# Extra TensorE keep-warm matmuls around the attention-to-FFN hand-over, and a new scratch column range for all keep-warm writes

A Trainium2 kernel in raw Bass, reviewed for correctness before it was run.

## The reference

~~~python
import numpy as np
import jax
import jax.numpy as jnp
def _softmax(x, axis=-1):
    return jax.nn.softmax(x, axis=axis)
def _gelu(x):
    return jax.nn.gelu(x, approximate=True)
def _silu(x):
    return jax.nn.silu(x)
def _sigmoid(x):
    return jax.nn.sigmoid(x)
def _layernorm(x, axis=-1, eps=1e-05):
    m = jnp.mean(x, axis=axis, keepdims=True)
    v = jnp.var(x, axis=axis, keepdims=True)
    return (x - m) / jnp.sqrt(v + eps)
def _scatter_add(tgt, idx, src, axis=0):
    return tgt.at[idx].add(src)
def _segment_sum(src, seg, n):
    return jax.ops.segment_sum(src, seg, n)
kernel_name = 'mk_xattn_ffn_d1_seqx_r8_db400c'
def setup_inputs(seed: int=0):
    np.random.seed(seed)
    _w = jnp.asarray
    def _rec_inputs():
        import jax
        import jax.numpy as jnp
        _rk = jax.random.key(seed)
        x = 7.22e-05 + 1 * jax.random.normal(jax.random.fold_in(_rk, 1), (4, 256, 256), jnp.float32)
        _lenS = 256 - jax.random.randint(jax.random.fold_in(_rk, 7), (4,), 0, max(1, 256 // 4) + 1, jnp.int32)
        _lenS2 = 256 - jax.random.randint(jax.random.fold_in(_rk, 8), (4,), 0, max(1, 256 // 4) + 1, jnp.int32)
        _ctx_1024P = jax.random.normal(jax.random.fold_in(_rk, 11), (4, 16, 128), jnp.float32)
        _ctx_1024c = jax.random.dirichlet(jax.random.fold_in(_rk, 511), 0.3 * jnp.ones((16,), jnp.float32), (4, 256))
        _ctx_1024t = jnp.einsum('bsk,bkd->bsd', _ctx_1024c, _ctx_1024P)
        _ctx_1024t = _ctx_1024t * jax.lax.rsqrt(jnp.mean(jnp.square(_ctx_1024t)) + 1e-12) * 0.953939
        ctx_1024 = 2.81802e-05 + 1.00001 * (_ctx_1024t + 0.3 * jax.random.normal(jax.random.fold_in(_rk, 611), (4, 256, 128), jnp.float32))
        return (x, ctx_1024)
    x, ctx_1024 = _rec_inputs()
    def _L0_xattn_setup():
        import jax, jax.numpy as jnp
        import numpy as np
        key = jax.random.key(seed)
        ks = jax.random.split(key, 6)
        B, L, N, C, D = (8, 64, 256, 128, 128)
        return {'teacher_logits': jax.random.normal(ks[0], (B, L, N), dtype=jnp.float32), 'teacher_features': jax.random.normal(ks[1], (B, N, C), dtype=jnp.float32), 'Wq': jax.random.normal(ks[2], (D, C), dtype=jnp.float32) * (1.0 / np.sqrt(C)), 'bq': jnp.zeros((D,), dtype=jnp.float32), 'Wk': jax.random.normal(ks[3], (D, C), dtype=jnp.float32) * (1.0 / np.sqrt(C)), 'bk': jnp.zeros((D,), dtype=jnp.float32)}
    _L0_xattn_all = _L0_xattn_setup()
    _L0_xattn_in = {k: v for k, v in _L0_xattn_all.items() if k in ('Wq', 'bq', 'Wk', 'bk')}
    del _L0_xattn_all
    def _L0_ffn_setup():
        import jax, jax.numpy as jnp
        import numpy as np
        D_MODEL = 256
        HIDDEN = 4 * D_MODEL
        B, S = (2, 512)
        def bit_linear(x, w, b):
            gamma_x = jnp.clip(jnp.max(jnp.abs(x), axis=-1, keepdims=True), 1e-05, None)
            scale_x = 127.0 / gamma_x
            x_dq = jnp.clip(jnp.round(x * scale_x), -128.0, 127.0) / scale_x
            x_ste = x + jax.lax.stop_gradient(x_dq - x)
            gamma_w = jnp.clip(jnp.mean(jnp.abs(w)), 1e-05, None)
            w_dq = jnp.clip(jnp.round(w / gamma_w), -1.0, 1.0) * gamma_w
            w_ste = w + jax.lax.stop_gradient(w_dq - w)
            return jnp.einsum('bsd,hd->bsh', x_ste, w_ste) + b
        key = jax.random.key(seed)
        ks = jax.random.split(key, 7)
        std = 0.02
        return {'x': jax.random.normal(ks[0], (B, S, D_MODEL), dtype=jnp.float32), 'gate_w': jax.random.normal(ks[1], (HIDDEN, D_MODEL), dtype=jnp.float32) * std, 'gate_b': jnp.zeros((HIDDEN,), dtype=jnp.float32), 'val_w': jax.random.normal(ks[2], (HIDDEN, D_MODEL), dtype=jnp.float32) * std, 'val_b': jnp.zeros((HIDDEN,), dtype=jnp.float32), 'out_w': jax.random.normal(ks[3], (D_MODEL, HIDDEN), dtype=jnp.float32) * std, 'out_b': jnp.zeros((D_MODEL,), dtype=jnp.float32)}
    _L0_ffn_all = _L0_ffn_setup()
    _L0_ffn_in = {k: v for k, v in _L0_ffn_all.items() if k in ('gate_w', 'gate_b', 'val_w', 'val_b', 'out_w', 'out_b')}
    del _L0_ffn_all
    return {'x': x, 'ctx_1024': ctx_1024, 'L0_xattn_Wq': _L0_xattn_in['Wq'], 'L0_xattn_bq': _L0_xattn_in['bq'], 'L0_xattn_Wk': _L0_xattn_in['Wk'], 'L0_xattn_bk': _L0_xattn_in['bk'], 'L0_ffn_gate_w': _L0_ffn_in['gate_w'], 'L0_ffn_gate_b': _L0_ffn_in['gate_b'], 'L0_ffn_val_w': _L0_ffn_in['val_w'], 'L0_ffn_val_b': _L0_ffn_in['val_b'], 'L0_ffn_out_w': _L0_ffn_in['out_w'], 'L0_ffn_out_b': _L0_ffn_in['out_b']}
def reference(x, ctx_1024, L0_xattn_Wq, L0_xattn_bq, L0_xattn_Wk, L0_xattn_bk, L0_ffn_gate_w, L0_ffn_gate_b, L0_ffn_val_w, L0_ffn_val_b, L0_ffn_out_w, L0_ffn_out_b):
    import jax
    import jax.numpy as jnp
    def _L0_xattn_ref(teacher_logits, teacher_features, Wq, bq, Wk, bk):
        import jax, jax.numpy as jnp
        import numpy as np
        query = jnp.einsum('bnc,dc->bnd', teacher_features, Wq) + bq
        key = jnp.einsum('bnc,dc->bnd', teacher_features, Wk) + bk
        energy = jnp.einsum('bnd,bmd->bnm', query, key)
        attention = jax.nn.softmax(energy, axis=-1)
        x_m = jnp.einsum('bln,bmn->blm', teacher_logits, attention)
        return x_m
    def _L0_ffn_ref(x, gate_w, gate_b, val_w, val_b, out_w, out_b):
        import jax, jax.numpy as jnp
        import numpy as np
        D_MODEL = 256
        HIDDEN = 4 * D_MODEL
        B, S = (2, 512)
        def bit_linear(x, w, b):
            gamma_x = jnp.clip(jnp.max(jnp.abs(x), axis=-1, keepdims=True), 1e-05, None)
            scale_x = 127.0 / gamma_x
            x_dq = jnp.clip(jnp.round(x * scale_x), -128.0, 127.0) / scale_x
            x_ste = x + jax.lax.stop_gradient(x_dq - x)
            gamma_w = jnp.clip(jnp.mean(jnp.abs(w)), 1e-05, None)
            w_dq = jnp.clip(jnp.round(w / gamma_w), -1.0, 1.0) * gamma_w
            w_ste = w + jax.lax.stop_gradient(w_dq - w)
            return jnp.einsum('bsd,hd->bsh', x_ste, w_ste) + b
        gate = jax.nn.silu(bit_linear(x, gate_w, gate_b))
        val = bit_linear(x, val_w, val_b)
        return bit_linear(gate * val, out_w, out_b)
    x = x + _L0_xattn_ref(_layernorm(x, axis=-1), ctx_1024, L0_xattn_Wq, L0_xattn_bq, L0_xattn_Wk, L0_xattn_bk)
    x = x + _L0_ffn_ref(_layernorm(x, axis=-1), L0_ffn_gate_w, L0_ffn_gate_b, L0_ffn_val_w, L0_ffn_val_b, L0_ffn_out_w, L0_ffn_out_b)
    return x
_drawn_inputs = setup_inputs
def setup_inputs(seed=0):
    import zlib
    import numpy as np
    out = dict(_drawn_inputs(seed))
    spreads = {'L0_xattn_bq': (0.0, 0.1),
     'L0_xattn_bk': (0.0, 2.0),
     'L0_ffn_gate_b': (0.0, 0.8),
     'L0_ffn_val_b': (0.0, 0.8),
     'L0_ffn_out_b': (0.0, 0.339)}
    factors = {'L0_ffn_gate_w': 6.306, 'L0_ffn_val_w': 5.962, 'L0_ffn_out_w': 5.443}
    for name, (base, spread) in spreads.items():
        noise = np.random.default_rng([zlib.crc32(name.encode()), seed]).standard_normal(out[name].shape)
        drawn = base * np.exp(spread * noise) if base else spread * noise
        out[name] = jnp.asarray(drawn.astype(out[name].dtype))
    for name, factor in factors.items():
        out[name] = (out[name] * factor).astype(out[name].dtype)
    return out
~~~

## The kernel before

This version passed the check below.

Parts that the change does not touch are left out, as marked.

~~~python
from contextlib import ExitStack
import concourse.bass as bass
from concourse import mybir
ALU = mybir.AluOpType
ACT = mybir.ActivationFunctionType
AX = mybir.AxisListType
F32 = mybir.dt.float32
BF16 = mybir.dt.bfloat16
F16 = mybir.dt.float16
I16 = mybir.dt.int16
P = 128
MAGIC = 12582912.0
SHIFT = 1536.0
MAGIC_H = MAGIC + 0x6600
QMAX = 127.0
LN_EPS = 1e-5
GAMMA_MIN = 1e-5
CMIN = GAMMA_MIN * LN_EPS ** 0.5
def xattn_ffn(nc, x_tok, x_T, ctx_T, wqk, w_gate, w_val, w_out, b_hidden, b_out, out):
    T, D = x_tok.shape[1], x_tok.shape[2]
    B, NK, S = x_T.shape[1], x_T.shape[2], x_T.shape[3]
    DH = (wqk.shape[1] - 2) // 2
    HID = w_gate.shape[2]
    TB = T // B
    KD = D // P
    KH = HID // P
    HC = HID // 2
    NCH = 2 * HID // HC
    NPART = 3
    KB = NPART * NPART
    WN = KD * HID
    HALF = WN // 2
    assert D == S == 256 and HC == 512 and NCH == 4 and KH * D == WN
    S_RING, P_RING, T_RING = 3, 5, 3
    EARLY = 5
    LATE = 5
    LAST = T - 1
    WARM = 12
    ctx = ExitStack()
    with ctx:
        def sb(name, shape, dt=F32):
            return ctx.enter_context(nc.sbuf_tensor(name, shape, dt))
        def sem(name):
            return ctx.enter_context(nc.semaphore(name))
# ... lines 45 to 47 left out
        wqk_sb = sb("wqk_sb", [P, 2 * DH + 2])
        w_sb = [sb(f"w_{n}", [P, WN]) for n in ("gate", "val", "out")]
        w_int = sb("w_int", [P, 3, 2, HALF], I16)
        w_ter = [sb(f"ter_{n}", [P, WN], BF16) for n in ("gate", "val", "out")]
        abs_junk = sb("abs_junk", [P, 2, HALF], BF16)
        bh_sb = sb("bh_sb", [NCH, HC])
# ... lines 54 to 60 left out
        ones = sb("ones", [P, P])
        warm = sb("warm", [P, 2 * P], BF16)
        table_junk = sb("table_junk", [P, 2])
        magic_h = sb("magic_h", [P, 1])
# ... lines 65 to 107 left out
        psG = ctx.enter_context(nc.psum_tensor("psG", [P, HID], F32))
        psV = ctx.enter_context(nc.psum_tensor("psV", [P, HID], F32))
        psT = ctx.enter_context(nc.psum_tensor("psT", [P, 2, HID], BF16))
        psO = ctx.enter_context(nc.psum_tensor("psO", [P, 2 * D], F32))
        psH = ctx.enter_context(nc.psum_tensor("psH", [P, 2 * D], F32))
        quarter = [psG[:, 0:HC], psG[:, HC:HID], psV[:, 0:HC], psV[:, HC:HID]]
        ps_q = [quarter[2 * (b % 2)][:, 0:S] for b in range(B)]
        ps_k = [quarter[2 * (b % 2) + 1][:, 0:S] for b in range(B)]
        ps_e = [psT[:, b % 2, :].bitcast(F32) for b in range(B)]
        ps_att = [psO[:], psH[:], psO[:], psH[:]]
        ps_y = [[quarter[0][:, 0:D], quarter[1][:, 0:D]], [quarter[2][:, 0:D], quarter[3][:, 0:D]],
                [ps_e[0][:, 0:D], ps_e[1][:, 0:D]], [psO[:, 0:D], psO[:, D:2 * D]]]
        ps_hT = psH[:, 0:128].bitcast(F16)
        ps_rT = psH[:, 128:256].bitcast(BF16)
        ALT = 5
# ... lines 123 to 125 left out
        l_ctx = [sem(f"l_ctx{i}") for i in range(3)]
        l_w = [[sem(f"l_w{n}{z}") for z in range(2)] for n in ("gate", "val", "out")]
        l_x = [sem(f"l_x{i}") for i in range(B)]
        l_xt = [sem(f"l_xt{i}") for i in range(B)]
# ... lines 130 to 148 left out
        abs_done, wsum_done, gw_done, rgw_done = (sem(n) for n in ("abs_done", "wsum_done", "gw_done", "rgw_done"))
        int_done = [[sem(f"int_done_{w}{z}") for z in range(2)] for w in ("gate", "val", "out")]
        ter_done = sem("ter_done")
        gate_done, val_done, sil_done, prod_done, pmax_done = (sem(n) for n in (
# ... lines 153 to 314 left out
        def _(dve):
            nc.vector.memset(warm[:], 1.0).then_inc(c_warm, 1)
            nc.vector.memset(ones[:], 1.0).then_inc(c_ones, 1)
            nc.vector.memset(magic_h[:], MAGIC_H).then_inc(c_magic_h, 1)
# ... lines 319 to 328 left out
            def row_max(b):
                dve.wait_ge(e_done, b + 1)
                nc.vector.tensor_reduce(nmax[:, b, :], ps_e[b].rearrange("p (m n) -> p m n", m=TB),
                                        AX.X, ALU.max, negate=True).then_inc(max_done, 1)
            def invert_sum(b):
                dve.wait_ge(exp_done, TB * (b + 1))
# ... lines 335 to 351 left out
            def h_max(b):
                a, e = b * TB, (b + 1) * TB
                for t in range(a, e):
                    dve.wait_ge(centre_done[t], 1)
                nc.vector.tensor_reduce(cmax[:, a:e], h[:, a:e, :], AX.X, ALU.max,
                                        apply_absolute_value=True).then_inc(cmax_done, 1)
            def scale_h(b):
                a, e = b * TB, (b + 1) * TB
                dve.wait_ge(cmax_done, b + 1)
                nc.vector.tensor_scalar(hstep[:, a:e], cmax[:, a:e], CMIN, 1.0 / QMAX, ALU.max,
                                        ALU.mult).then_inc(hstep_done, 1)
                dve.wait_ge(hstep_done, b + 1)
                nc.vector.reciprocal(qs[:, a:e], hstep[:, a:e]).then_inc(qs_done, 1)
            def scales_h(b):
                a, e = b * TB, (b + 1) * TB
                dve.wait_ge(gam_done, b + 1)
                dve.wait_ge(gw_done, 2)
                nc.vector.scalar_tensor_tensor(s_gv[:, a:e, :], gam[:, a:e].unsqueeze(2).to_broadcast([P, TB, 2]),
                                               -1.0, gw[:, 0:2].unsqueeze(1).to_broadcast([P, TB, 2]),
                                               ALU.mult, ALU.mult).then_inc(sgv_done, 1)
                dve.wait_ge(sgv_done, b + 1)
                nc.vector.reciprocal(r_gv[:, a:e, :], s_gv[:, a:e, :]).then_inc(rgv_done, 1)
            def inverse_parts(b):
                a, e = b * TB, (b + 1) * TB
                dve.wait_ge(rgv_done, b + 1)
                if b == 0:
                    dve.wait_ge(c_rcols, 1)
                cols = r_cols[:, a:e, :].rearrange("p t (w q c) -> p t w q c", w=2, c=32)
                whole = r_gv[:, a:e, :].unsqueeze(3).to_broadcast([P, TB, 2, 2 * NPART])
                rest = r_rest[:, a:e]
                part = [cols[:, :, :, :, NPART * i:NPART * (i + 1)] for i in range(NPART)]
                nc.vector.tensor_copy(part[0], whole).then_inc(r_step[b], 1)
                dve.wait_ge(r_step[b], 1)
                nc.vector.tensor_tensor(rest, whole, part[0], ALU.subtract).then_inc(r_step[b], 1)
                dve.wait_ge(r_step[b], 2)
                nc.vector.tensor_copy(part[1], rest).then_inc(r_step[b], 1)
                dve.wait_ge(r_step[b], 3)
                nc.vector.tensor_tensor(rest, rest, part[1], ALU.subtract).then_inc(r_step[b], 1)
                dve.wait_ge(r_step[b], 4)
                nc.vector.tensor_copy(part[2], rest).then_inc(r_step[b], 1)
                nc.vector.tensor_scalar(gmin[:, a:e], r_gv[:, a:e, 1], -GAMMA_MIN, 1.0 / QMAX, ALU.mult,
                                        ALU.mult).then_inc(r_step[b], 1)
            def gamma_w(w):
                dve.wait_ge(wsum_done, w + 1)
                nc.vector.tensor_scalar(gw[:, w:w + 1], ps_ws[w], 1.0 / (P * WN), GAMMA_MIN,
                                        ALU.mult, ALU.max).then_inc(gw_done, 1)
            def scales_w(w):
                dve.wait_ge(gw_done, w + 1)
                nc.vector.reciprocal(rgw[:, w:w + 1], gw[:, w:w + 1]).then_inc(rgw_done, 1)
            def clip(w, z):
                dve.wait_ge(int_done[w][z], 1)
                nc.vector.tensor_scalar(w_ter[w][:, z * HALF:(z + 1) * HALF], w_int[:, w, z, :], 1.0, -1.0,
                                        ALU.min, ALU.max).then_inc(ter_done, 1)
            def times_value(t):
                dve.wait_ge(sil_done, t + 1)
                dve.wait_ge(val_done, t + 1)
                if t >= P_RING:
                    dve.wait_ge(pT_ps, t - P_RING + 1)
                nc.vector.tensor_tensor(prod[:, t % P_RING, :], psV[:], sil[:, t % S_RING, :],
                                        ALU.mult).then_inc(prod_done, 1)
            def times_value_half(i):
                dve.wait_ge(sil_done, T)
                dve.wait_ge(val_half[i], 1)
                dve.wait_ge(pT_ps, LAST - P_RING + 1)
                half = slice(i * HC, (i + 1) * HC)
                nc.vector.tensor_tensor(prod[:, LAST % P_RING, half], psV[:, half], sil[:, LAST % S_RING, half],
                                        ALU.mult).then_inc(prod_done, 1)
            def p_max(t):
                dve.wait_ge(prod_done, t + 1 if t < LAST else T + 1)
                nc.vector.tensor_reduce(pmax[:, t:t + 1], prod[:, t % P_RING, :], AX.X, ALU.max,
                                        apply_absolute_value=True).then_inc(pmax_done, 1)
            def gamma_p(t):
                dve.wait_ge(pmax_done, t + 1)
                dve.wait_ge(r_step[t // TB], 6)
                nc.vector.tensor_scalar(pgam[:, t:t + 1], pmax[:, t:t + 1], 1.0 / QMAX, gmin[:, t:t + 1],
                                        ALU.mult, ALU.max).then_inc(pgam_done, 1)
            def invert_gamma_p(t):
                dve.wait_ge(pgam_done, t + 1)
                nc.vector.reciprocal(pqs[:, t:t + 1], pgam[:, t:t + 1]).then_inc(pqs_done, 1)
            def add_residual(t):
                dve.wait_ge(o_done, t + 1)
                dve.wait_ge(zb_done, t + 1)
                dve.wait_ge(so_done, t + 1)
                nc.vector.scalar_tensor_tensor(res[:, t, :], ps_o[t], s_o[:, t:t + 1], res[:, t, :],
                                               ALU.mult, ALU.add).then_inc(res_done[t], 1)
            def p_round_half(i):
                dve.wait_ge(pqs_done, LAST + 1)
                part = prod[:, LAST % P_RING, i * HC:(i + 1) * HC]
                nc.vector.tensor_scalar(part, part, pqs[:, LAST:LAST + 1], MAGIC_H, ALU.mult,
                                        ALU.add).then_inc(round_half[i], 1)
            def p_copy_half(i):
                dve.wait_ge(pT_ps_half[i], 1)
                dve.wait_ge(o_done, LAST - T_RING + 1)
                nc.vector.tensor_scalar(pT[:, LAST % T_RING, i * HC:(i + 1) * HC],
                                        psT_h[1 - i][:, i * HC:(i + 1) * HC], SHIFT, None,
                                        ALU.subtract).then_inc(pT_sb_half[i], 1)
            row_max(0); row_max(1); invert_sum(0); normalise(0); stats_x(0, 2); stats_x(2, 4); invert_sum(1);
            row_max(2); normalise(1); row_max(3); add_x(0); invert_sum(2); stats_x2(0); add_x(1); mean_x2(0);
            stats_x2(1); gamma_w(0); mean_x2(1); stats_x(4, 6); invert_sum(3); scales_w(0); h_max(0);
            stats_x(6, 8); scale_h(0); add_x(2); add_x(3); stats_x2(2); stats_x2(3); mean_x2(2); gamma_w(1);
            mean_x2(3); scales_h(0); scales_w(1); inverse_parts(0); h_max(1); add_x(4); add_x(5); clip(0, 0);
            clip(0, 1); scale_h(1); clip(1, 0); clip(1, 1); scales_h(1); add_x(6); add_x(7); stats_x2(4);
            stats_x2(5); stats_x2(6); mean_x2(4); stats_x2(7); mean_x2(5); mean_x2(6); mean_x2(7);
            times_value(0); h_max(2); h_max(3); scale_h(2); scale_h(3); scales_h(2); times_value(1); p_max(0);
            scales_h(3); times_value(2); gamma_p(0); p_max(1); invert_gamma_p(0); times_value(3); gamma_p(1);
            gamma_w(2); invert_gamma_p(1); scales_w(2); p_max(2); times_value(4); clip(2, 0); gamma_p(2);
            clip(2, 1); invert_gamma_p(2); p_max(3); gamma_p(3); times_value(5); invert_gamma_p(3); p_max(4);
            p_max(5); gamma_p(4); gamma_p(5); times_value(6); invert_gamma_p(4); p_max(6); invert_gamma_p(5);
            gamma_p(6); invert_gamma_p(6); times_value_half(0); times_value_half(1); p_max(7); gamma_p(7);
            invert_gamma_p(7); p_round_half(1); add_residual(5); p_copy_half(1); add_residual(6);
            add_residual(7)
        @block.scalar
        def _(act):
            act.dma_start(wqk_sb[:], wqk).then_inc(l_wqk, 16)
            act.dma_start(bh_sb[:], b_hidden).then_inc(l_bh, 16)
            act.wait_ge(c_ones, 1)
            nc.scalar.activation(table_junk[:, 0:1], ones[:, 0:1], ACT.Exp)
            def q_out(b):
                act.wait_ge(q_ps, b + 1)
                nc.scalar.activation(qT[:, b * S:(b + 1) * S], ps_q[b], ACT.Identity,
                                     bias=wqk_sb[:, 2 * DH:2 * DH + 1]).then_inc(q_sb, 1)
            def k_out(b):
                act.wait_ge(k_ps, b + 1)
                nc.scalar.activation(kT[:, b * S:(b + 1) * S], ps_k[b], ACT.Identity,
                                     bias=wqk_sb[:, 2 * DH + 1:2 * DH + 2]).then_inc(k_sb, 1)
            def exps(b):
                act.wait_ge(max_done, b + 1)
                for m in range(TB):
                    nc.scalar.activation(prob[:, b, m, :], ps_e[b][:, m * S:(m + 1) * S], ACT.Exp,
                                         bias=nmax[:, b, m:m + 1],
                                         accum_out=esum[:, b, m:m + 1]).then_inc(exp_done, 1)
            def centre_x2(t):
                act.wait_ge(mv2_done, t + 1)
                nc.scalar.activation(h[:, t, :], x2[:, t, :], ACT.Identity, bias=mv2[:, t, 0:1],
                                     scale=-1.0).then_inc(centre_done[t], 1)
            def abs_sum(w, z):
                act.wait_ge(l_w[w][z], 16)
                if w:
                    act.wait_ge(abs_done, 2 * w + z - 1)
                nc.scalar.activation(abs_junk[:, z, :], w_sb[w][:, z * HALF:(z + 1) * HALF], ACT.Abs,
                                     accum_out=asum[:, w, z:z + 1]).then_inc(abs_done, 1)
            def to_int(w, z):
                act.wait_ge(rgw_done, w + 1)
                nc.scalar.activation(w_int[:, w, z, :], w_sb[w][:, z * HALF:(z + 1) * HALF], ACT.Copy,
                                     scale=rgw[:, w:w + 1]).then_inc(int_done[w][z], 1)
            def att_copy(b):
                act.wait_ge(att_ps, b + 1)
                nc.scalar.copy(attT[:, b].rearrange("p k m -> p (k m)"), ps_att[b]).then_inc(att_sb, 1)
            def h_copy(t):
                act.wait_ge(c_magic_h, 2)
                act.wait_ge(hT_ps, t + 1)
                if t % TB == 0:
                    nc.scalar.copy(rT[:, t:t + TB].rearrange("p t m -> p (t m)"), ps_rT).then_inc(rT_sb, 1)
                nc.scalar.activation(hT[:, t].rearrange("p k m -> p (k m)"), ps_hT, ACT.Identity,
                                     bias=unshift[:]).then_inc(hT_sb, 1)
            def load_silu():
                act.wait_ge(c_ones, 1)
                nc.scalar.activation(table_junk[:, 1:2], ones[:, 0:1], ACT.Silu)
            def silu(t):
                act.wait_ge(gate_done, t + 1)
                act.wait_ge(sgv_done, t // TB + 1)
                if t >= S_RING:
                    act.wait_ge(prod_done, t - S_RING + 1)
                nc.scalar.activation(sil[:, t % S_RING, :], psG[:], ACT.Silu,
                                     scale=s_gv[:, t, 0:1]).then_inc(sil_done, 1)
            def p_copy(t):
                act.wait_ge(c_magic_h, 2)
                act.wait_ge(pT_ps, t + 1)
                if t >= T_RING:
                    act.wait_ge(o_done, t - T_RING + 1)
                nc.scalar.activation(pT[:, t % T_RING, :], psT_h[t % 2], ACT.Identity,
                                     bias=unshift[:]).then_inc(pT_sb[t], 1)
            def scale_product(t):
                act.wait_ge(o_done, t + 1)
                act.wait_ge(so_done, t + 1)
                act.wait_ge(nmr1_done, 1)
                nc.scalar.activation(o_early[:, t % EARLY, :], ps_o[t], ACT.Identity, bias=nmr1[:, t:t + 1],
                                     scale=s_o[:, t:t + 1]).then_inc(o_read, 1)
            def p_round_half(i):
                act.wait_ge(pqs_done, LAST + 1)
                part = prod[:, LAST % P_RING, i * HC:(i + 1) * HC]
                nc.scalar.activation(part, part, ACT.Identity, bias=magic_h[:],
                                     scale=pqs[:, LAST:LAST + 1]).then_inc(round_half[i], 1)
            def p_copy_half(i):
                act.wait_ge(pT_ps_half[i], 1)
                act.wait_ge(o_done, LAST - T_RING + 1)
                nc.scalar.activation(pT[:, LAST % T_RING, i * HC:(i + 1) * HC],
                                     psT_h[1 - i][:, i * HC:(i + 1) * HC], ACT.Identity,
                                     bias=unshift[:]).then_inc(pT_sb_half[i], 1)
            k_out(0); q_out(0); k_out(1); q_out(1); q_out(2); exps(0); k_out(2); k_out(3); exps(1); q_out(3);
            att_copy(0); abs_sum(0, 0); exps(2); abs_sum(0, 1); exps(3); centre_x2(0); centre_x2(1);
            att_copy(1); att_copy(2); abs_sum(1, 0); abs_sum(1, 1); to_int(0, 0); centre_x2(2); centre_x2(3);
            att_copy(3); to_int(1, 0); h_copy(0); abs_sum(2, 0); load_silu(); silu(0); h_copy(1); centre_x2(4);
            centre_x2(5); centre_x2(6); centre_x2(7); h_copy(2); silu(1); abs_sum(2, 1); h_copy(3); silu(2);
            h_copy(4); silu(3); h_copy(5); silu(4); to_int(2, 0); h_copy(6); p_copy(0); silu(5);
            scale_product(0); h_copy(7); p_copy(1); silu(6); p_copy(2); scale_product(1); p_copy(3); silu(7);
            scale_product(2); p_copy(4); p_copy(5); scale_product(3); p_copy(6); p_round_half(0);
            scale_product(4); p_copy_half(0)
        @block.tensor
        def _(pe):
            def keep_warm(n, bank):
                for _ in range(n):
                    nc.tensor.matmul(bank[:, 0:2 * P], warm[:, 0:P], warm[:], start=True, stop=True)
            pe.wait_ge(c_warm, 1)
            keep_warm(WARM, ps_e[0])
            def project(b, w, ps, out_sem, done):
                pe.wait_ge(l_wqk, 16)
                pe.wait_ge(l_ctx[min(b, 2)], 16)
                if b >= 2:
                    pe.wait_ge(out_sem, b - 1)
                nc.tensor.matmul(ps[b], wqk_sb[:, w * DH:(w + 1) * DH], ctx_sb[:, b * S:(b + 1) * S],
                                 start=True, stop=True).then_inc(done, 1)
            def project_q(b):
                project(b, 0, ps_q, q_sb, q_ps)
            def project_k(b):
                project(b, 1, ps_k, k_sb, k_ps)
            def energy(b):
                pe.wait_ge(q_sb, b + 1)
                pe.wait_ge(k_sb, b + 1)
                if b >= 2:
                    pe.wait_ge(exp_done, TB * (b - 1))
                for m in range(TB):
                    mm = nc.tensor.matmul(ps_e[b][:, m * S:(m + 1) * S],
                                          qT[:, b * S + m * P:b * S + (m + 1) * P], kT[:, b * S:(b + 1) * S],
                                          start=True, stop=True)
                mm.then_inc(e_done, 1)
            def att_transpose(b):
                pe.wait_ge(c_id, 2)
                if b >= 2:
                    pe.wait_ge(att_sb, b - 1)
                elif b == 1:
                    pe.wait_ge(gw_done, 1)
                pe.wait_ge(norm_done[b], TB)
                for k in range(NK):
                    for m in range(TB):
                        mm = nc.tensor.transpose(ps_att[b][:, k * S + m * P:k * S + (m + 1) * P],
                                                 prob[:, b, m, k * P:(k + 1) * P], ident[:])
                mm.then_inc(att_ps, 1)
            def apply_att(b):
                pe.wait_ge(att_sb, b + 1)
                pe.wait_ge(l_xt[b], 16)
                if b == 0:
                    pe.wait_ge(q_sb, B)
                elif b == 1:
                    pe.wait_ge(k_sb, B)
                elif b == 2:
                    pe.wait_ge(exp_done, TB * B)
                for i in range(TB):
                    for k in range(NK):
                        mm = nc.tensor.matmul(ps_y[b][i], xt_sb[:, b, k, i * P:(i + 1) * P], attT[:, b, k, :],
                                              start=(k == 0), stop=(k == NK - 1))
                    if b < 3 or i == TB - 1:
                        mm.then_inc(y_done, 1 if b < 3 else TB)
            def weight_sum(w):
                pe.wait_ge(c_ones, 1)
                pe.wait_ge(abs_done, 2 * w + 2)
                if w == 1:
                    pe.wait_ge(x2_done, 2 * TB)
                elif w == 2:
                    pe.wait_ge(x2_done, T)
                for z in range(2):
                    mm = nc.tensor.matmul(ps_ws[w], ones[:], asum[:, w, z:z + 1], start=(z == 0), stop=(z == 1))
                mm.then_inc(wsum_done, 1)
            def h_transpose(t):
                pe.wait_ge(c_id, 3)
                pe.wait_ge(h_round_done, t + 1)
                if t:
                    pe.wait_ge(hT_sb, t)
                else:
                    pe.wait_ge(att_sb, B)
                for k in range(KD):
                    mm = nc.tensor.transpose(ps_hT[:, k * P:(k + 1) * P], h_h[:, t, k * P:(k + 1) * P], ident_h[:])
                if t % TB == 0:
                    pe.wait_ge(r_step[t // TB], 5)
                    for i in range(TB):
                        mm = nc.tensor.transpose(ps_rT[:, i * P:(i + 1) * P], r_cols[:, t + i, :], ident16[:])
                mm.then_inc(hT_ps, 1)
            def gate(t):
                pe.wait_ge(hT_sb, t + 1)
                if t == 0:
                    pe.wait_ge(x2_done, TB)
                else:
                    pe.wait_ge(sil_done, t)
                for k in range(KD):
                    if t == 0:
                        pe.wait_ge(ter_done, 1 + k)
                    for c in range(2):
                        nc.tensor.matmul(psG[:, c * HC:(c + 1) * HC], hT[:, t, k, :],
                                         w_ter[0][:, k * HID + c * HC:k * HID + (c + 1) * HC],
                                         start=(k == 0), stop=False)
            def biases(t):
                pe.wait_ge(rT_sb, t // TB + 1)
                if t == 0:
                    pe.wait_ge(l_rows, 16 * KB)
                for g in range(NCH):
                    if g == 2 and t == 0:
                        pe.wait_ge(x2_done, 2 * TB)
                        pe.wait_ge(gw_done, 2)
                    elif g == 2:
                        pe.wait_ge(prod_done, t)
                    mm = nc.tensor.matmul((psG, psV)[g // 2][:, g % 2 * HC:(g % 2 + 1) * HC],
                                          rT[32 * g:32 * g + KB, t, :], bias_rows[32 * g:32 * g + KB, :],
                                          start=(g >= 2), stop=(g < 2), tile_position=(32 * g, 0))
                    if g == 1:
                        mm.then_inc(gate_done, 1)
            def value(t):
                if t < LAST:
                    for k in range(KD):
                        if t == 0:
                            pe.wait_ge(ter_done, 3 + k)
                        for c in range(2):
                            mm = nc.tensor.matmul(psV[:, c * HC:(c + 1) * HC], hT[:, t, k, :],
                                                  w_ter[1][:, k * HID + c * HC:k * HID + (c + 1) * HC],
                                                  start=False, stop=(k == KD - 1))
                    mm.then_inc(val_done, 1)
                    return
                for c in range(2):
                    for k in range(KD):
                        mm = nc.tensor.matmul(psV[:, c * HC:(c + 1) * HC], hT[:, t, k, :],
                                              w_ter[1][:, k * HID + c * HC:k * HID + (c + 1) * HC],
                                              start=False, stop=(k == KD - 1))
                    mm.then_inc(val_half[c], 1)
            def p_transpose(t):
                pe.wait_ge(c_id, 3)
                pe.wait_ge(pround_done[t], 1)
                if t >= 2:
                    pe.wait_ge(pT_sb[t - 2], 1)
                else:
                    pe.wait_ge(x2_done, 3 * TB)
                for k in range(KH):
                    mm = nc.tensor.transpose(psT_h[t % 2][:, k * P:(k + 1) * P],
                                             prod_h[t % P_RING][:, k * P:(k + 1) * P], ident_h[:])
                mm.then_inc(pT_ps, 1)
            def p_transpose_half(i):
                pe.wait_ge(round_half[i], 1)
                pe.wait_ge(pT_sb[LAST - 2 + i], 1)
                for k in range(i * KH // 2, (i + 1) * KH // 2):
                    mm = nc.tensor.transpose(psT_h[1 - i][:, k * P:(k + 1) * P],
                                             prod_h[LAST % P_RING][:, k * P:(k + 1) * P], ident_h[:])
                mm.then_inc(pT_ps_half[i], 1)
            def last_product(t):
                if t < LAST:
                    pe.wait_ge(pT_sb[t], 1)
                if t == 0:
                    pe.wait_ge(ter_done, 6)
                    pe.wait_ge(gw_done, 3)
                elif t == ALT:
                    pe.wait_ge(hT_sb, T)
                else:
                    before = t - 1 if t < ALT else t - 2
                    if before < LATE:
                        pe.wait_ge(o_read, before + 1)
                    else:
                        pe.wait_ge(res_done[before], 1)
                for k in range(KH):
                    if t == LAST and k % (KH // 2) == 0:
                        pe.wait_ge(pT_sb_half[2 * k // KH], 1)
                    mm = nc.tensor.matmul(ps_o[t], pT[:, t % T_RING, k * P:(k + 1) * P],
                                          w_ter[2][:, k * D:(k + 1) * D], start=(k == 0), stop=(k == KH - 1))
                mm.then_inc(o_done, 1)
            project_k(0); project_q(0); project_q(1); project_k(1); energy(0); project_q(2); energy(1);
            project_k(2); project_k(3); project_q(3); att_transpose(0); energy(2); energy(3); apply_att(0);
            weight_sum(0); att_transpose(1); att_transpose(2); apply_att(1); att_transpose(3); weight_sum(1);
            apply_att(2); h_transpose(0); apply_att(3); gate(0); biases(0); h_transpose(1); value(0);
            h_transpose(2); gate(1); biases(1); value(1); gate(2); h_transpose(3); weight_sum(2); biases(2);
            value(2); h_transpose(4); gate(3); biases(3); value(3); h_transpose(5); gate(4); h_transpose(6);
            biases(4); value(4); p_transpose(0); gate(5); p_transpose(1); biases(5); h_transpose(7); value(5);
            last_product(0); gate(6); biases(6); p_transpose(2); value(6); p_transpose(3); last_product(1);
            gate(7); biases(7); last_product(2); p_transpose(4); value(7); p_transpose(5); last_product(3);
            p_transpose(6); last_product(4); last_product(5); p_transpose_half(0); p_transpose_half(1);
            last_product(6); last_product(7)
def kernel(x, ctx_1024, L0_xattn_Wq, L0_xattn_bq, L0_xattn_Wk, L0_xattn_bk, L0_ffn_gate_w, L0_ffn_gate_b,
           L0_ffn_val_w, L0_ffn_val_b, L0_ffn_out_w, L0_ffn_out_b):
    import numpy as np
    import concourse.bacc as bacc
    from concourse import mybir as mb
    from concourse.bass_utils import run_bass_kernel_spmd
    x, c = np.asarray(x), np.asarray(ctx_1024)
    B, S, D = x.shape
    C = c.shape[2]
    def rows_to_partitions(a):
        return a.reshape(-1, 128, a.shape[-1]).transpose(1, 0, 2)
    laid = {
        "x_tok": rows_to_partitions(x.reshape(B * S, D)),
        "x_T": x.transpose(2, 0, 1).reshape(D // 128, 128, B, S).transpose(1, 2, 0, 3),
        "ctx_T": c.transpose(2, 0, 1).reshape(C, B * S),
        "wqk": np.concatenate([np.asarray(L0_xattn_Wq).T, np.asarray(L0_xattn_Wk).T,
                               np.asarray(L0_xattn_bq)[:, None], np.asarray(L0_xattn_bk)[:, None]], axis=1),
        "w_gate": rows_to_partitions(np.asarray(L0_ffn_gate_w).T),
        "w_val": rows_to_partitions(np.asarray(L0_ffn_val_w).T),
        "w_out": rows_to_partitions(np.asarray(L0_ffn_out_w).T),
        "b_hidden": np.concatenate([np.asarray(L0_ffn_gate_b), np.asarray(L0_ffn_val_b)]).reshape(4, -1),
        "b_out": np.asarray(L0_ffn_out_b),
    }
    nc = bacc.Bacc("TRN2", target_bir_lowering=False, num_devices=1)
    arrays, args = {}, []
    for name, a in laid.items():
        arrays[f"in_{name}"] = np.ascontiguousarray(a)
        args.append(nc.dram_tensor(f"in_{name}", a.shape, mb.dt.from_np(a.dtype), kind="ExternalInput").ap())
    out = nc.dram_tensor("out_x", (B * S, D), mb.dt.from_np(x.dtype), kind="ExternalOutput").ap()
    xattn_ffn(nc, *args, out)
    r = run_bass_kernel_spmd(nc, [arrays], core_ids=[0])
    return r.results[0]["out_x"].reshape(B, S, D)
~~~

## The change

TensorE idles while the vector and scalar engines prepare the first FFN tile, and its clock can fall back to half rate. The change fills these waits with dummy bf16 matmuls: 3 after `apply_att(2)`, 3 after `apply_att(3)`, 5 after `biases(0)` and 8 after `value(0)`. Their results are thrown away. They go to columns 256 to 511 of the `ps_e[1]` bank, the half that holds no attention output, so that `ps_y[2][1]` in columns 0 to 255 keeps its data.

~~~diff
--- before.py
+++ after.py
@@ -550,9 +550,9 @@
         @block.tensor
         def _(pe):
             def keep_warm(n, bank):
                 for _ in range(n):
-                    nc.tensor.matmul(bank[:, 0:2 * P], warm[:, 0:P], warm[:], start=True, stop=True)
+                    nc.tensor.matmul(bank[:, 2 * P:4 * P], warm[:, 0:P], warm[:], start=True, stop=True)
             pe.wait_ge(c_warm, 1)
             keep_warm(WARM, ps_e[0])
             def project(b, w, ps, out_sem, done):
                 pe.wait_ge(l_wqk, 16)
@@ -711,10 +711,11 @@
                 mm.then_inc(o_done, 1)
             project_k(0); project_q(0); project_q(1); project_k(1); energy(0); project_q(2); energy(1);
             project_k(2); project_k(3); project_q(3); att_transpose(0); energy(2); energy(3); apply_att(0);
             weight_sum(0); att_transpose(1); att_transpose(2); apply_att(1); att_transpose(3); weight_sum(1);
-            apply_att(2); h_transpose(0); apply_att(3); gate(0); biases(0); h_transpose(1); value(0);
-            h_transpose(2); gate(1); biases(1); value(1); gate(2); h_transpose(3); weight_sum(2); biases(2);
+            apply_att(2); keep_warm(3, ps_e[1]); h_transpose(0); apply_att(3); keep_warm(3, ps_e[1]); gate(0);
+            biases(0); keep_warm(5, ps_e[1]); h_transpose(1); value(0); keep_warm(8, ps_e[1]); h_transpose(2);
+            gate(1); biases(1); value(1); gate(2); h_transpose(3); weight_sum(2); biases(2);
             value(2); h_transpose(4); gate(3); biases(3); value(3); h_transpose(5); gate(4); h_transpose(6);
             biases(4); value(4); p_transpose(0); gate(5); p_transpose(1); biases(5); h_transpose(7); value(5);
             last_product(0); gate(6); biases(6); p_transpose(2); value(6); p_transpose(3); last_product(1);
             gate(7); biases(7); last_product(2); p_transpose(4); value(7); p_transpose(5); last_product(3);
~~~

## The check

The check is the build for the chip, then a run in the instruction-level simulator with its race detector on. The run must end, and the outputs must be finite and agree with the reference within bounds. The ways it can end:

A. it passes
B. a data race: two accesses to the same memory (SBUF, PSUM or DRAM) that nothing orders, a PSUM bank conflict among them
C. a semaphore race: a wait that different increments can meet, or an increment or clear that is not ordered with a wait and can change what the wait sees
D. deadlock or hang: instructions wait on each other for ever, whether the build finds the cycle, the simulator stops, or the run times out
E. NaN or inf turns up in an output or on the way
F. wrong values: finite, but they differ from the reference by more than the check allows
G. a read of memory that was never written or still holds another tile's data, or an access out of bounds
H. the build refuses the kernel: no space, an operand or instruction that the hardware rules do not allow, or a check of the builder such as low-precision accumulation
I. the chip stops the program with an error

## The review, before the run

Sizes: T = 8, B = 4, TB = 2, D = S = 256, HID = 1024. `ps_e[b]` is `psT[:, b % 2, :].bitcast(F32)`: 512 fp32 columns, exactly one 2 KiB bank. `keep_warm` now writes `bank[:, 2 * P:4 * P]`, columns 256 to 511, which is in bounds and within one bank.

**Opening warm-up, `keep_warm(WARM, ps_e[0])`.** `energy(0)` later overwrites all 512 columns on the same engine with `start=True`. Safe.

**Earlier readers of the new target.** `exps(3)` and `row_max(3)` read all of `ps_e[1]`. `apply_att(2)` first executes `pe.wait_ge(exp_done, TB * B)`, which is 8. `exps(3)` itself waits for `max_done`, so both reads are over. Safe.

**Later users.** `p_transpose(1)` writes the whole of `psT_h[1]` from the same engine before `p_copy(1)` reads it. No leftover value of 128 reaches an output.

**Accumulation bits.** `start=True` clears the written-bits of the whole bank but not its data. Both groups of `apply_att(2)` have stopped by then. `energy` already relies on this, since its second `start=True` leaves columns 0 to 255 readable. The groups open across the later calls are in psV, a different bank. Values are unaffected.

**Semaphores.** The new matmuls neither increment nor wait, so every count is unchanged and no cycle appears. `warm` is covered by `c_warm` at the head of the PE stream.

**Bank sharing with `ps_y[2][1]`: the doubtful place.** `ps_y[2]` is `[ps_e[0][:, 0:D], ps_e[1][:, 0:D]]`, so the output of `apply_att(2)` for i = 1 lies in the lower half of the bank that `keep_warm` now writes. Its reader is `add_x(5)` on VectorE. The body of `add_x` is left out, but its place in the DVE stream and the `x2_done` waits show this. It is released by the `y_done` increment of `apply_att(2)`, which fires before the first `keep_warm(3, ps_e[1])`.

- First batch: nothing makes `add_x(5)` wait for these matmuls, and PE does not wait for `add_x(5)`.
- Second batch: in between, PE waits for `h_round_done`, `att_sb` and `r_step[0]` at 5. The DVE order is `inverse_parts(0); h_max(1); add_x(4); add_x(5); clip(0, 0)`, so `r_step` at 5 precedes `add_x(5)`. This batch is unordered too.
- Third and fourth batches: `gate(0)` has waited for `ter_done` at 1 and 2, which come from the clips behind `add_x(5)`. These are ordered.

So six matmuls write a bank that VectorE may be reading. The columns are disjoint, but the Trainium skill's PSUM page says a TensorE write and a VectorE read in one bank and quadrant collide whatever the columns. All 128 partitions are used, so no quadrant separates them.

The old code keeps this discipline throughout. `apply_att(3)` puts both halves in psO and signals only after both (`if b < 3 or i == TB - 1`). `p_transpose_half` sends its halves to different banks. `last_product` waits for each earlier read of its bank rather than alternating the halves of psO. No unordered same-bank pair is visible in the old schedule; the new calls introduce one.

**Would it show?** By rough timing, `add_x(5)` falls after batch one and probably during `apply_att(3)`, before batch two. A test for actual overlap in time might miss it. A detector that asks for ordering per bank would report it, and one that compares only byte ranges would pass it. Ordering per bank seems the likeliest reading. A wait for `x2_done` at 3 * TB, as in `p_transpose`, would order the pair, but would also remove the purpose of the early batches.

Least trust: the first two `keep_warm(3, ps_e[1])` calls against `add_x(5)`.

Chances: A 27%, B 66%, C 1%, D 1%, E 1%, F 1%, G 1%, H 1%, I 1%.

Forecast: B

## The result

The version failed with a data race.

~~~text
PsumBankConflict: PSUM bank conflict (core 0): DVE READ(psT) and the earlier PE WRITE(psT) both use PSUM bank 5, partitions 0-31, and nothing orders them: the earlier instruction is PE instruction #74 and engine DVE is only synchronized with PE instructions through #60. Two engines may not access one 2048-byte PSUM bank within the same 32-partition quadrant at the same time, reads included and whether or not their bytes overlap (here partitions 0-127 on PE and 0-127 on DVE): the bank is one single-ported RAM per partition and the hardware does not arbitrate. On trn2 the NEFF runs to completion and NRT reports TRAINIUM_NC_ERROR_TYPE_PSUM_COLLISION (NRT_EXEC_COMPLETED_WITH_ERR, code 1004), a colliding read can return corrupted data and a colliding Activation or DVE write is mostly dropped; measured for every pairing of a PE write, an Activation read or write and a DVE read or write in one block, clean across quadrants and across banks. Order the two with a semaphore wait, or put them on different banks. (neuron-cc's scheduler fences such pairs, in a pass concourse does not run; Tile serializes the accesses to each PSUM bank.)
Prior Instruction I-951 :  PE Matmult out=[dt.float32@psT_set+768:[[1024, 128], [1, 256]]] in=[dt.bfloat16@warm_set:[[256, 128], [1, 256]], dt.bfloat16@warm_set:[[256, 128], [1, 128]]] start_tensor_calc=True stop_tensor_calc=True tile_size=(128, 128) tile_position=(0, 0) 
Current Instruction I-449 : DVE TensorScalarPtr wait:S[rstd1_done]>=6 out=[dt.float32@x2_set+1280:[[2048, 128], [1, 256]]] in=[dt.float32@psT_set+512:[[1024, 128], [1, 256]], dt.float32@rstd1_set+5:[[8, 128], [1, 1]], dt.float32@x2_set+1280:[[2048, 128], [1, 256]]] op0=AluOpType.mult reverse0=False op1=AluOpType.add reverse1=False apply_transpose=False is_tensor_scalar_addr=False is_scalar_tensor_tensor=True is_tensor_tensor_scan=False negate_second_output=False  update:S[x2_done]++1
~~~

## The repair

A later version passed the same check. Against the failing version:

~~~diff
--- before.py
+++ after.py
@@ -545,21 +545,28 @@
             centre_x2(5); centre_x2(6); centre_x2(7); h_copy(2); silu(1); abs_sum(2, 1); h_copy(3); silu(2);
             h_copy(4); silu(3); h_copy(5); silu(4); to_int(2, 0); h_copy(6); p_copy(0); silu(5);
             scale_product(0); h_copy(7); p_copy(1); silu(6); p_copy(2); scale_product(1); p_copy(3); silu(7);
             scale_product(2); p_copy(4); p_copy(5); scale_product(3); p_copy(6); p_round_half(0);
             scale_product(4); p_copy_half(0)
         @block.tensor
         def _(pe):
             def keep_warm(n, bank):
                 for _ in range(n):
-                    nc.tensor.matmul(bank[:, 2 * P:4 * P], warm[:, 0:P], warm[:], start=True, stop=True)
+                    nc.tensor.matmul(bank[:, 0:2 * P], warm[:, 0:P], warm[:], start=True, stop=True)
             pe.wait_ge(c_warm, 1)
             keep_warm(WARM, ps_e[0])
+            def fill_v(n):
+                pe.wait_ge(x2_done, 2 * TB)
+                pe.wait_ge(gw_done, 2)
+                keep_warm(n, quarter[2])
+            def fill_t(n):
+                pe.wait_ge(x2_done, 3 * TB)
+                keep_warm(n, ps_e[0])
             def project(b, w, ps, out_sem, done):
                 pe.wait_ge(l_wqk, 16)
                 pe.wait_ge(l_ctx[min(b, 2)], 16)
                 if b >= 2:
                     pe.wait_ge(out_sem, b - 1)
                 nc.tensor.matmul(ps[b], wqk_sb[:, w * DH:(w + 1) * DH], ctx_sb[:, b * S:(b + 1) * S],
                                  start=True, stop=True).then_inc(done, 1)
             def project_q(b):
                 project(b, 0, ps_q, q_sb, q_ps)
@@ -706,21 +713,20 @@
                 for k in range(KH):
                     if t == LAST and k % (KH // 2) == 0:
                         pe.wait_ge(pT_sb_half[2 * k // KH], 1)
                     mm = nc.tensor.matmul(ps_o[t], pT[:, t % T_RING, k * P:(k + 1) * P],
                                           w_ter[2][:, k * D:(k + 1) * D], start=(k == 0), stop=(k == KH - 1))
                 mm.then_inc(o_done, 1)
             project_k(0); project_q(0); project_q(1); project_k(1); energy(0); project_q(2); energy(1);
             project_k(2); project_k(3); project_q(3); att_transpose(0); energy(2); energy(3); apply_att(0);
             weight_sum(0); att_transpose(1); att_transpose(2); apply_att(1); att_transpose(3); weight_sum(1);
-            apply_att(2); keep_warm(3, ps_e[1]); h_transpose(0); apply_att(3); keep_warm(3, ps_e[1]); gate(0);
-            biases(0); keep_warm(5, ps_e[1]); h_transpose(1); value(0); keep_warm(8, ps_e[1]); h_transpose(2);
-            gate(1); biases(1); value(1); gate(2); h_transpose(3); weight_sum(2); biases(2);
+            apply_att(2); h_transpose(0); apply_att(3); fill_v(4); gate(0); biases(0); fill_t(6); h_transpose(1);
+            value(0); fill_t(10); h_transpose(2); gate(1); biases(1); value(1); gate(2); h_transpose(3); weight_sum(2); biases(2);
             value(2); h_transpose(4); gate(3); biases(3); value(3); h_transpose(5); gate(4); h_transpose(6);
             biases(4); value(4); p_transpose(0); gate(5); p_transpose(1); biases(5); h_transpose(7); value(5);
             last_product(0); gate(6); biases(6); p_transpose(2); value(6); p_transpose(3); last_product(1);
             gate(7); biases(7); last_product(2); p_transpose(4); value(7); p_transpose(5); last_product(3);
             p_transpose(6); last_product(4); last_product(5); p_transpose_half(0); p_transpose_half(1);
             last_product(6); last_product(7)
 def kernel(x, ctx_1024, L0_xattn_Wq, L0_xattn_bq, L0_xattn_Wk, L0_xattn_bk, L0_ffn_gate_w, L0_ffn_gate_b,
            L0_ffn_val_w, L0_ffn_val_b, L0_ffn_out_w, L0_ffn_out_b):
     import numpy as np
~~~

## Which parts matter

Each of these was run through the same check:

- only the part of the repair at lines 554 to 557 (from `nc.tensor.matmul(bank[:, 2 * P:4 * P], warm[:, 0:P], warm[:], start=Tr`) of the failing version: failed with a data race, as before

## Why

The fault is the first two new calls, `apply_att(2); keep_warm(3, ps_e[1]); h_transpose(0); apply_att(3); keep_warm(3, ps_e[1]);`. They write a PSUM bank that VectorE may still have to read, and no semaphore orders the two.

`ps_e[1]` is the second half of `psT` viewed as fp32: 512 columns, or one 2 KiB bank. The new `bank[:, 2 * P:4 * P]` gives fp32 offset 512 + 256 = 768, the message's `psT_set+768`. The reader is at `psT_set+512`, 256 columns wide. That is `ps_e[1][:, 0:D]`, the second entry of `ps_y[2]`. The read writes `x2_set+1280`; 1280 / 256 = 5, so it is `add_x(5)`. The columns are disjoint but the bank is the same, and both use partitions 0 to 127.

The numbers fit a count of matmuls and transposes from 1:

| Code | Last number |
|---|---|
| opening warm-up | 12 |
| eight projections, `energy(0)`, `energy(1)` | 24 |
| `att_transpose(0)`, `energy(2)`, `energy(3)` | 32 |
| `apply_att(0)`, `weight_sum(0)` | 38 |
| `att_transpose(1)`, `att_transpose(2)` | 46 |
| `apply_att(1)`, `att_transpose(3)`, `weight_sum(1)` | 56 |
| `apply_att(2)` | 60 |
| first batch of 3 | 63 |
| `h_transpose(0)` (2 + 2) | 67 |
| `apply_att(3)` | 71 |
| second batch of 3 | 74 |

So #60 carries the `y_done` increment of `apply_att(2)`, the last PE event DVE is known to have waited for. #74 is the last matmul of the second batch. The first batch, #61 to #63, also lies beyond #60 and is equally unordered, though the message does not name it.

In the other direction, PE does not wait for `add_x(5)` either. On the way to #74 it needs `r_step[0]` at 5, but DVE runs `inverse_parts(0); h_max(1); add_x(4); add_x(5);`, so that count is reached before the read.

The repair cures this in its call list. The batch after `apply_att(2)` is gone. The batch after `apply_att(3)` becomes `fill_v(4)`: it moves to `quarter[2]` in `psV` and first waits for `x2_done` at 2 * TB and `gw_done` at 2. `biases(0)` already demands those same two waits before its own first write to `psV`. The later batches become `fill_t`, which waits for `x2_done` at 3 * TB = 6. `add_x(0)` to `add_x(5)` run in order on DVE with one increment each, so 6 means that both `psT` banks have been read. Every filler after the opening warm-up thus follows the last earlier reader of its bank on another engine. That is real ordering, not a silenced check.

The run of a part agrees. Lines 554 to 557 cover the return to `bank[:, 0:2 * P]` and the definitions of `fill_v` and `fill_t`, with the old calls left in place. That version still failed with a data race. Going back to the old column range is therefore no cure by itself; without a wait, columns 0 to 255 would be the bytes that `add_x(5)` reads. The definitions do nothing until called.

The change of `fill_t` from `ps_e[1]` to `ps_e[0]` and the larger counts (6 and 10) do not bear on the fault. By the code the third and fourth failing batches were already ordered, since `gate(0)` waits for `ter_done` from clips behind `add_x(5)`; not run.

The evidence does not settle whether the first batch alone would fail, whether the repaired calls would pass with columns 256 to 511, or whether the two accesses ever overlapped in time. No run shown answers these.

## On a chip

It can do harm: the Trainium skill's PSUM page reports that a TensorE write and a VectorE read in one bank and quadrant, even at disjoint columns, raise `PSUM_COLLISION` (status 1004) and can corrupt the read, here an attention output added into `x2`. Harm needs the two accesses to overlap in time, which nothing in the code prevents and nothing shown proves.

## The review in hindsight

The review named the fault and the right letter. The deciding step was to look past the disjoint columns: it placed `ps_y[2][1]` in the bank of `ps_e[1]`, found `add_x(5)` as its reader, and checked both directions. `r_step` at 5 precedes `add_x(5)` in the DVE list, so PE's waits prove nothing about that read. It also sorted the four batches correctly by the code, and its proposed wait, "`x2_done` at 3 * TB", is the one in `fill_t`.

One step was weak: "`add_x(5)` falls after batch one and probably during `apply_att(3)`, before batch two". The message calls #74, the last matmul of batch two, the earlier access, so that estimate is not borne out. It was a guess about timing, and the ordering argument did not need it. It did feed the doubt that left 27% on passing.

## What to carry to other kernels

When filler matmuls are added to keep TensorE busy, treat their scratch target as a whole bank: unused columns beside live data are not free space, because two engines may not share a bank and quadrant unordered. For each inserted call, find the last earlier access to that bank by another engine, read or write, and the wait in the filler's own stream that follows it. A wait on an event earlier in the reader's queue than the read does not count. If no such wait exists at that point, look for a bank whose earlier accesses are known to be done, or wait for them. Check as well that the filler overwrites no data still to be read, that its `start=True` falls into no open accumulation group of that bank, and that the next access by another engine is ordered after it.
